# A change to a kernel

A Trainium2 kernel in raw Bass. Each change is traced through the code before it is run; then its result is given, and at the end why.

## The inputs

From the reference program:

~~~python
kernel_name = 'mk_perceiver_d2_seqx_r4_7ed8b7'
~~~

The reference program's inputs, by name, type and shape:

~~~text
x: float32 [16, 64, 256]
ctx_768: float32 [16, 1601, 192]
mask_BxS_bf1: bool [16, 64]
mask_BxS2_bf1: bool [16, 1601]
L0_xattn_Wq: float32 [256, 256]
L0_xattn_bq: float32 [256]
L0_xattn_Wk: float32 [192, 256]
L0_xattn_bk: float32 [256]
L0_xattn_Wv: float32 [192, 256]
L0_xattn_bv: float32 [256]
L0_xattn_Wo: float32 [256, 256]
L0_xattn_bo: float32 [256]
L0_attn_Wh: float32 [256, 256]
L0_attn_bh: float32 [256]
L0_attn_Wq: float32 [256, 256]
L0_attn_bq: float32 [256]
L0_attn_Wk: float32 [256, 256]
L0_attn_bk: float32 [256]
L0_attn_Wv: float32 [256, 256]
L0_attn_bv: float32 [256]
L0_attn_beta: float32 [256]
L0_attn_ln_w: float32 [256]
L0_attn_ln_b: float32 [256]
L0_attn_Wo: float32 [256, 256]
L0_attn_bo: float32 [256]
L0_ffn_gate_w: float32 [16, 256]
L0_ffn_w_gate: float32 [16, 256, 128]
L0_ffn_w_up: float32 [16, 256, 128]
L0_ffn_w_down: float32 [16, 128, 256]
L0_ffn_ws_gate: float32 [256, 128]
L0_ffn_ws_up: float32 [256, 128]
L0_ffn_ws_down: float32 [128, 256]
L1_xattn_Wq: float32 [256, 128]
L1_xattn_Wk: float32 [192, 128]
L1_xattn_Wv: float32 [192, 256]
L1_xattn_W_film_in: float32 [256, 512]
L1_xattn_b_film_in: float32 [512]
L1_xattn_W_film_out: float32 [256, 512]
L1_xattn_b_film_out: float32 [512]
L1_xattn_g_norm_in: float32 [256]
L1_xattn_b_norm_in: float32 [256]
L1_xattn_g_norm_out: float32 [256]
L1_xattn_b_norm_out: float32 [256]
L1_xattn_g_ffn: float32 [256]
L1_xattn_b_ffn: float32 [256]
L1_xattn_W1: float32 [256, 1024]
L1_xattn_b1: float32 [1024]
L1_xattn_W2: float32 [1024, 256]
L1_xattn_b2: float32 [256]
L1_xattn_log_dt: float32 [256]
L1_xattn_A_re: float32 [256, 64]
L1_xattn_A_im: float32 [256, 64]
L1_xattn_C_re: float32 [256, 64]
L1_xattn_C_im: float32 [256, 64]
L1_xattn_D_skip: float32 [256]
L1_xattn_mod_gate: float32 []
L1_attn_q_w: float32 [256, 256]
L1_attn_k_w: float32 [256, 256]
L1_attn_v_w: float32 [256, 256]
L1_attn_w1: float32 [32, 256]
L1_attn_w2: float32 [1024, 32]
L1_attn_conv_w: float32 [1024, 3]
L1_attn_bt_w: float32 [32, 256]
L1_attn_bt_b: float32 [32]
L1_attn_o_w: float32 [256, 512]
L1_attn_omega: float32 [1, 1, 1, 2]
L1_attn_phi: float32 [1, 1, 1, 2]
L1_ffn_gate_w: float32 [256, 8]
L1_ffn_w1: float32 [8, 256, 1024]
L1_ffn_w2: float32 [8, 1024, 256]
~~~

## The kernel

This version passes the check below. Parts that the changes do not touch are left out, as marked.

~~~python
from contextlib import ExitStack
import concourse.bass as bass
from concourse import mybir
ALU = mybir.AluOpType
ACT = mybir.ActivationFunctionType
AX = mybir.AxisListType
F32 = mybir.dt.float32
U32 = mybir.dt.uint32
U8 = mybir.dt.uint8
ds = bass.ds
P = 128
B, T, D = 16, 64, 256
TILES = B * T // P
KD = D // P
C, CH = 192, 96
NK = 1601
KC = -(-NK // P)
# ... lines 18 to 23 left out
class Core:
    def __init__(self, nc, ctx, ins):
        self.nc, self.ctx, self.ins = nc, ctx, ins
        self.x = ctx.enter_context(nc.sbuf_tensor("x_resident", [P, TILES, D], F32))
        self.ident = ctx.enter_context(nc.sbuf_tensor("ident", [P, P], F32))
# ... lines 29 to 37 left out
        for sem, value in waits:
# ... lines 39 to 41 left out
    def sem(self, name):
        return self.ctx.enter_context(self.nc.semaphore(name))
    def stage(self, build):
        with ExitStack() as stack:
            taken = []
            def sem(name):
                taken.append(stack.enter_context(self.nc.semaphore(name)))
                return taken[-1]
# ... lines 50 to 52 left out
            with self.nc.Block() as block:
                @block.gpsimd
                def _(pool):
                    first = 0
                    for n in range(1, len(numbers) + 1):
                        if n == len(numbers) or numbers[n] != numbers[n - 1] + 1:
                            pool.sem_clear(range(numbers[first], numbers[n - 1] + 1))
                            first = n
class Chain:
    def __init__(self, sem, eng, base=0):
        self.sem, self.eng, self.base, self.n = sem, eng, base, 0
# ... lines 64 to 70 left out
    def link(self, ins):
        self.step(ins)
        self.wait()
class LayerNorm:
    def __init__(self, core, stack, name, transposed=True, source=None, affine=None):
        self.core, self.name = core, name
        self.source, self.affine = source or core.x, affine
        nc = core.nc
        sb = lambda n, s: stack.enter_context(nc.sbuf_tensor(f"{name}_ln_{n}", s, F32))
        self.stats = sb("stats", [P, TILES, 6])
        self.mv = sb("mean_var", [P, TILES, 2])
# ... lines 82 to 106 left out
    def tensor(self, pe):
        for g in range(TILES // 2):
            pe.wait_ge(self.xn_ready, 2 * g + 2)
            for k in range(KD):
                for u in range(2):
                    last = self.core.nc.tensor.transpose(
# ... lines 113 to 159 left out
def cross_attention(core):
    nc, ins, ps, flat = core.nc, core.ins, core.psum, core.flat
    DH, PAIRS = 16, 8
    with ExitStack() as stack:
        sb = lambda n, s: stack.enter_context(nc.sbuf_tensor(f"xa_{n}", s, F32))
        sem = lambda n: core.sem(f"xa_{n}")
# ... lines 166 to 176 left out
        prob = sb("prob", [P, 2, NK])
        probT = sb("probT", [P, KC, P])
# ... lines 179 to 191 left out
        t_ps, t_act, t_dve = sem("probs_turned"), sem("probT_by_act"), sem("probT_by_dve")
# ... lines 193 to 386 left out
def linear_attention(core):
    nc, ins, ps = core.nc, core.ins, core.psum
    PAIRS = TILES // 2
    with ExitStack() as stack:
        sb = lambda n, s: stack.enter_context(nc.sbuf_tensor(f"la_{n}", s, F32))
        sem = lambda n: core.sem(f"la_{n}")
# ... lines 393 to 404 left out
        stats, mv, std = sb("stats", [P, 2, 6]), sb("mv", [P, 2, 2]), sb("std", [P, 2])
# ... lines 406 to 550 left out
def experts_top2(core):
    nc, ins, ps = core.nc, core.ins, core.psum
    E, M, SCALE = 16, 128, 2.5
    with ExitStack() as stack:
        sb = lambda n, s, t=F32: stack.enter_context(nc.sbuf_tensor(f"m2_{n}", s, t))
        sem = lambda n: core.sem(f"m2_{n}")
# ... lines 557 to 561 left out
        top, at = sb("top", [P, TILES, 8]), sb("at", [P, TILES, 8], U32)
# ... lines 563 to 646 left out
        def _(dve):
# ... lines 648 to 669 left out
            def turn(j, slot, e):
# ... lines 671 to 674 left out
                for g in range(4):
                    dve.wait_ge(y_ps, 4 * j + g + 1)
                    for t in (2 * g, 2 * g + 1):
                        w = route[:, ds(e, 1), t] if not isinstance(e, int) else route[:, e:e + 1, t]
                        last = v.scalar_tensor_tensor(core.x[:, t, :], ps[:, 4 + g, (t % 2) * D:(t % 2 + 1) * D],
# ... lines 680 to 693 left out
        self.core = core
# ... lines 695 to 780 left out
        sb = lambda n, s: stack.enter_context(nc.sbuf_tensor(f"powers_{n}", s, F32))
# ... lines 782 to 813 left out
def topk_attention(core, xn, cT, ln):
    nc, ins, ps, flat = core.nc, core.ins, core.psum, core.flat
    H, DH, PAIRS, TOP = 4, 32, 2, 32
    MASKED, TAKEN = 1e30, -3e38
    with ExitStack() as stack:
        sb = lambda n, s, t=F32: stack.enter_context(nc.sbuf_tensor(f"tk_{n}", s, t))
        sem = lambda n: core.sem(f"tk_{n}")
        wq, wkT = sb("wq", [P, KD, P]), sb("wkT", [P, C])
        qT = sb("qT", [P, TILES * P])
        qw = sb("qw", [CH, 2, H, TILES * P])
# ... lines 824 to 827 left out
        s, left = sb("scores", [P, 2, NK]), sb("left", [P, 2, NK])
# ... lines 829 to 841 left out
        t_ps, t_sb, c_ps, cs_ready, f_ps, f_sb = sem("attn_turned"), sem("attnT_ready"), sem("c_in_psum"), sem("c_scaled"), sem("c_folded"), sem("folded_ready")
# ... lines 843 to 868 left out
        def _(pool):
# ... lines 870 to 877 left out
            with pool.Fori(0, TILES) as i:
# ... lines 879 to 884 left out
                nc.gpsimd.tensor_copy(tmt[:], tmask[:, ds(2 * i, 2)]).then_inc(tmt_ready, 1)
                for u in range(4):
                    pool.wait_ge(e_done, 4 * i + u + 1)
                    nc.gpsimd.tensor_tensor(e_all[:], e_all[:], e_left[:], ALU.subtract).then_inc(a_ready, 1)
# ... lines 889 to 896 left out
        def _(pe):
# ... lines 898 to 926 left out
            def weigh(i, h, g):
# ... lines 928 to 931 left out
                for c in (KC - 1, *range(KC - 1)):
                    mm = nc.tensor.transpose(flat[0:width(c), TCOL + c * P:TCOL + (c + 1) * P],
                                             e_all[:, c * P:c * P + width(c)], core.ident[:])
                    if c in (KC - 1, KC - 2):
                        mm.then_inc(t_ps, 1)
# ... lines 937 to 957 left out
        def _(act):
# ... lines 959 to 964 left out
            for n in range(2):
                for h in range(H):
                    for c in range(2):
                        act.wait_ge(qw_ps, g + 1)
                        nc.scalar.activation(qw[:, c, h, n * 512:(n + 1) * 512], ps[0:CH, g % 4, :], ACT.Copy).then_inc(qw_sb, 1)
                        g += 1
            with act.Fori(0, TILES) as i:
                def bring(u):
# ... lines 973 to 977 left out
                    nc.scalar.activation(s[:, u % 2, :], flat[:, 0:NK], ACT.Copy).then_inc(s_sb, 1)
                def exps(u):
                    n, one = 4 * i + u, slice(u % 2, u % 2 + 1)
                    act.wait_ge(picked, n + 1)
                    act.wait_ge(t_ps, 2 * n)
# ... lines 983 to 987 left out
                    nc.scalar.activation(e_left[:], left[:, u % 2, :], ACT.Exp, bias=nmax[:, one]).then_inc(e_done, 1)
                def rest(u):
                    n = 4 * i + u
                    act.wait_ge(t_ps, 2 * n + 1)
                    nc.scalar.activation(aT[0:KLAST, KC - 1, :], ps[0:KLAST, 7, 0:P], ACT.Copy).then_inc(t_sb, 1)
                    act.wait_ge(t_ps, 2 * n + 2)
                    nc.scalar.activation(aT[:, 0:KC - 1, :].rearrange("p a b -> p (a b)"),
                                         flat[:, TCOL:TCOL + (KC - 1) * P], ACT.Copy).then_inc(t_sb, 1)
                    act.wait_ge(c_ps, n + 1)
                    act.wait_ge(scale_ready, n + 1)
                    nc.scalar.activation(cs[:], flat[:, CCOL:CCOL + C], ACT.Copy, scale=scale[:, u % 2:u % 2 + 1]).then_inc(cs_ready, 1)
                    act.wait_ge(f_ps, n + 1)
                    nc.scalar.activation(part[:, u % 2, :, ds((2 * i + u // 2) * T, T)],
                                         ps[0:CH, 4, 0:2 * T].rearrange("p (c t) -> p c t", c=2), ACT.Copy).then_inc(f_sb, 1)
# ... lines 1002 to 1012 left out
        def _(dve):
            ln.vector(dve)
            with dve.Fori(0, TILES) as i:
                for u in range(4):
# ... lines 1017 to 1019 left out
                    for r in range(TOP // 8):
                        best = top[:, u % 2, 8 * r:8 * r + 8]
                        src = s[:, u % 2, :] if r == 0 else left[:, u % 2, :]
# ... lines 1023 to 1030 left out
            nc.vector.tensor_tensor(cT[:], part[:, 0], part[:, 1], ALU.add).then_inc(c_done, 1)
def filtered_ffn(core, xn, cT, kernel):
    nc, ins, ps = core.nc, core.ins, core.psum
    HID = 1024
    NT = TILES * P
    with ExitStack() as stack:
        sb = lambda n, s: stack.enter_context(nc.sbuf_tensor(f"ff_{n}", s, F32))
        sem = lambda n: core.sem(f"ff_{n}")
# ... lines 1039 to 1050 left out
        with ExitStack() as inner:
# ... lines 1052 to 1054 left out
            def _(sp):
                for dst, n in ((params, "params"), (gate, None), (wv, "wv"), (wf, "film"), (film_bias, "film_bias"),
                               (w1, "w1"), (w2, "w2"), (b1, "b1"), (b2, "b2")):
                    src = ins["ff_" + n] if n else ins["ff_gate"].broadcast_to([P, 1])
                    sp.dma_start(dst[:], src).then_inc(w_loaded, 16)
# ... lines 1060 to 1084 left out
            def _(act):
                ln.scalar(act)
                for n in range(2):
                    for m in range(KD):
                        act.wait_ge(ct_ps, 2 * n + m + 1)
                        nc.scalar.activation(ct[:, m, n * 512:(n + 1) * 512], ps[:, 4 + 2 * n + m, :],
                                             ACT.Copy).then_inc(ct_sb, 1)
# ... lines 1092 to 1129 left out
        with ExitStack() as inner:
            block = inner.enter_context(nc.Block())
            @block.tensor
            def _(pe):
                pe.wait_ge(y_ready, 2)
                for g in range(TILES // 2):
                    for u in range(2):
                        for k in range(KD):
                            mm = nc.tensor.transpose(ps[:, g, (2 * u + k) * P:(2 * u + k + 1) * P],
                                                     y[:, k, (2 * g + u) * P:(2 * g + u + 1) * P], core.ident[:])
# ... lines 1140 to 1203 left out
def filtered_cross_attention(core):
    nc = core.nc
    with ExitStack() as stack:
        ln = LayerNorm(core, stack, "tk")
        cT = stack.enter_context(nc.sbuf_tensor("cT", [CH, 2, TILES * P], F32))
        topk_attention(core, ln.xn, cT, ln)
        filtered_ffn(core, ln.xn, cT, core.filter.kernel)
def path_attention(core):
    nc, ins, ps, flat = core.nc, core.ins, core.psum, core.flat
    G, NT = 4, TILES * P
    LEVELS = (2, 4, 8, 16, 32)
    with ExitStack() as stack:
        sb = lambda n, s: stack.enter_context(nc.sbuf_tensor(f"pa_{n}", s, F32))
        sem = lambda n: core.sem(f"pa_{n}")
        w, wb, q, k = (sb(n, [P, G, NT]) for n in ("w", "wb", "q", "k"))
        v2 = sb("v2", [P, B, P])
        wo = sb("wo", [P, KD, 2, D])
# ... lines 1221 to 1230 stand in the diff
        with ExitStack() as inner:
            ln = LayerNorm(core, inner, "pa")
            isb = lambda n, s: inner.enter_context(nc.sbuf_tensor(f"pa_{n}", s, F32))
            w1, w2 = isb("w1", [P, KD, 32]), isb("w2", [32, 2, G, P])
            w32 = isb("w32", [32, NT])
# ... lines 1236 to 1248 left out
            SLABS = [("k", k), ("q", q), ("beta", wb)]
            @block.sync
            def _(sp):
                for dst, n in ((w1, "w1"), (w2, "w2"), (conv, "conv"), (bb, "beta_bias"), (wv, "wv"), (wo, "wo")):
                    sp.dma_start(dst[:], ins["pa_" + n]).then_inc(w_loaded, 16)
# ... lines 1254 to 1256 left out
                    sp.dma_start(wsm[:, m % 2], ins["pa_" + SLABS[m // G][0]][m % G]).then_inc(slab_loaded[m % 2], 16)
            @block.gpsimd
            def _(pool):
                c = Chain(chained, pool)
                g = nc.gpsimd
# ... lines 1262 to 1272 stand in the diff
                    select(causal[rows, :], [[-1, T]], 0, 1, -1e30)
                def same_blocks(s, o):
                    c.link(g.memset(o, 1.0))
                    select(o, [[-s, P // s], [0, s]], 0, 1, 0.0)
                    select(o, [[s, P // s], [0, s]], s - 1, -1, 0.0)
# ... lines 1278 to 1293 stand in the diff
                same_blocks(16, blocks[:])
                g.memset(same[:], 0.0).then_inc(masks, 1)
            @block.tensor
            def _(pe):
# ... lines 1298 to 1334 left out
                for b in range(B):
# ... lines 1336 to 1345 left out
            def _(act):
                ln.scalar(act)
                for n in range(2):
                    act.wait_ge(l_ps, n + 1)
                    nc.scalar.activation(w32[:, n * 512:(n + 1) * 512], ps[0:32, 4 + n, :], ACT.Copy).then_inc(l_sb, 1)
                act.wait_ge(w_loaded, 6 * 16)
                m = 0
                for g in range(G):
                    for a in range(2):
                        for n in range(2):
                            act.wait_ge(r_ps, 4 * g + 2 * a + n + 1)
                            act.wait_ge(c_done, 2 * g)
                            nc.scalar.activation(raw[:, a, n * 512:(n + 1) * 512], ps[:, 2 * a + n, :],
                                                 ACT.Copy).then_inc(r_sb, 1)
                    for _ in range(3):
                        kind, dst = SLABS[m // G]
                        for n in range(2):
                            act.wait_ge(p_ps, 2 * m + n + 1)
                            o = dst[:, m % G, n * 512:(n + 1) * 512]
                            if kind == "beta":
                                nc.scalar.activation(o, ps[:, 6 + n, :], ACT.Sigmoid, bias=bb[:, m % G:m % G + 1]).then_inc(p_sb, 1)
                            else:
                                nc.scalar.activation(o, ps[:, 6 + n, :], ACT.Copy).then_inc(p_sb, 1)
# ... lines 1369 to 1375 left out
                for n in range(4):
                    act.wait_ge(v_ps, n + 1)
                    nc.scalar.activation(v2[:, 4 * n:4 * n + 4, :].rearrange("p b c -> p (b c)"), ps[:, n, :],
                                         ACT.Copy).then_inc(v_sb, 1)
            @block.vector
            def _(dve):
# ... lines 1382 to 1384 left out
                sixteens = core.ident[:].rearrange("p (a b c) -> p b a c", b=2, c=16)
                for r in range(2):
                    c.step(v.reduce_sum(pair_mask[:, r:r + 1], sixteens[:, r], AX.XY))
                by = lambda a: a.rearrange("p (b t) -> p b t", b=B)
                for g in range(G):
                    dve.wait_ge(r_sb, 4 * g + 4)
                    dve.wait_ge(n_used, g)
                    for a in range(2):
                        src, o = by(raw[:, a, :]), by(ab[:, a, :])
                        c.link(v.tensor_scalar(o, src, conv[:, a, g, 2:3], None, ALU.mult))
                        c.link(v.scalar_tensor_tensor(o[:, :, 1:T], src[:, :, 0:T - 1], conv[:, a, g, 1:2], o[:, :, 1:T],
                                                      ALU.mult, ALU.add))
                        v.scalar_tensor_tensor(o[:, :, 2:T], src[:, :, 0:T - 2], conv[:, a, g, 0:1], o[:, :, 2:T],
                                               ALU.mult, ALU.add).then_inc(c_done, 1)
                    dve.wait_ge(s_done, g + 1)
                    wide = lambda a: a.unsqueeze(1).broadcast_to([P, B, T])
# ... lines 1401 to 1406 left out
                    c.link(v.reciprocal(ab[:, 0, :], ab[:, 0, :]))
                    v.tensor_tensor(wg, wg, ab[:, 0, :], ALU.mult).then_inc(n_used, 1)
                dve.wait_ge(p_sb, 24)
                dve.wait_ge(n_used, G)
# ... lines 1411 to 1424 stand in the diff
        o = sb("o", [P, 16, 16])
# ... lines 1426 to 1436 stand in the diff
            ("logits_in_psum", "logits_ready", "max_step", "shifted", "exp_done", "sum_step", "den_ready"))
        pt_ps, pt_sb, o_ps, o_sb, ot_ps, ot_sb, y_ps, y_done = (sem(n) for n in
            ("prob_turned", "probT_ready", "o_in_psum", "o_ready", "o_turned", "oT_ready", "y_in_psum", "y_done"))
        NL = len(LEVELS)
        NI = NL - 1
        half = (slice(0, T), slice(T, P))
        with ExitStack() as inner:
            block = inner.enter_context(nc.Block())
            four = lambda m: m.unsqueeze(1).broadcast_to([P, 4, m.shape[-1]])
            strip = lambda j: slice(32 * j, 32 * j + 32)
            pairs = lambda m: m.rearrange("p (r c) -> p r c", r=2).unsqueeze(1).broadcast_to([P, 4, 2, T])
# ... lines 1448 to 1475 stand in the diff
                                pool.wait_ge(x_ps, G * (NI * b + n - 2) + g + 1)
                            g_.tensor_tensor(split(cT[:, n % 2, g]), both(mt[:, g]), pairs(levelT[:, n, :]), ALU.mult
                                             ).then_inc(level_ready, 1)
                        if n == 1:
                            if not first:
                                pool.wait_ge(log_ps, G * b)
                            for r in range(2):
                                g_.tensor_tensor(qt[:, :, r, :], q[:, :, cols],
                                                 pair_mask[:, r:r + 1].unsqueeze(2).broadcast_to([P, G, T]), ALU.mult
                                                 ).then_inc(qk_ready, 1)
                            g_.tensor_copy(kt[:], k[:, :, cols]).then_inc(qk_ready, 1)
                    g_.tensor_copy(vt[:], v2[:, ds(b, 1), :].rearrange("p a c -> p (a c)")).then_inc(vt_ready, 1)
                batch(0, True)
                with pool.Fori(1, B) as b:
                    batch(b, False)
# ... lines 1491 to 1517 stand in the diff
                def weigh(b):
                    pe.wait_ge(pt_sb, 2 * b + 2)
# ... lines 1520 to 1580 stand in the diff
                        pe.wait_ge(level_ready, G * (NL * b + NL - 1) + g + 1)
                        pe.wait_ge(first_sb, G * b + g + 1)
                        for j in range(4):
# ... lines 1584 to 1604 stand in the diff
                pe.wait_ge(ot_sb, KD * B)
                for t in range(TILES):
                    for c in range(KD):
                        for r in range(2):
                            mm = mmul(ps[:, t, 0:D], oT[:, c, r, t * P:(t + 1) * P],
                                      wo[:, c, r, :], start=(c + r == 0), stop=(c + r == 2))
                    mm.then_inc(y_ps, 1)
            @block.scalar
            def _(act):
# ... lines 1614 to 1621 stand in the diff
                    a.activation(prob[:], prob[:], ACT.Exp, bias=core.zero[:]).then_inc(e_done, 1)
# ... lines 1623 to 1656 stand in the diff
                    for g in range(G):
# ... lines 1658 to 1664 stand in the diff
                batch(B - 1, False, True)
                exponentials(B - 1)
                probs_turned(B - 1)
                out_turned(B - 1)
            @block.vector
            def _(dve):
                v = nc.vector
# ... lines 1672 to 1678 stand in the diff
                    v.tensor_reduce(mx[:], prob[:], AX.X, ALU.max).then_inc(max_step, 1)
                    dve.wait_ge(max_step, b + 1)
                    v.tensor_tensor(prob[:], prob[:], mx[:].unsqueeze(2).broadcast_to([P, 16, T]), ALU.subtract).then_inc(shifted, 1)
                def sums(b):
                    dve.wait_ge(e_done, b + 1)
                    v.tensor_reduce(den[:], prob[:], AX.X, ALU.add).then_inc(sum_step, 1)
                    dve.wait_ge(sum_step, b + 1)
                    v.reciprocal(den[:], den[:]).then_inc(den_ready, 1)
                def divide(b):
# ... lines 1688 to 1730 stand in the diff
                for step in (log_out, shift, sums, divide):
                    step(B - 1)
                for t in range(TILES):
                    dve.wait_ge(y_ps, t + 1)
                    v.tensor_tensor(core.x[:, t, :], ps[:, t, 0:D], core.x[:, t, :],
                                    ALU.add).then_inc(y_done, 1)
def expert_choice(core):
    nc, ins, ps = core.nc, core.ins, core.psum
    E, HID, CAP = 8, 1024, 16
    J, SLOTS = HID // P, B * CAP
    NT, PER = TILES * P, SLOTS // TILES
    with ExitStack() as stack:
        sb = lambda n, s, t=F32: stack.enter_context(nc.sbuf_tensor(f"ec_{n}", s, t))
        sem = lambda n: core.sem(f"ec_{n}")
# ... lines 1745 to 1750 left out
        top = sb("top", [E, B, 8])
# ... lines 1752 to 1761 left out
        pt_ps, pt_sb, slot_ready, st_ps, hot_ready, weighted = (sem(n) for n in ("p_turned", "pT_ready", "slots_ready", "slots_turned", "hot_ready", "hot_weighted"))
# ... lines 1763 to 1766 left out
        def _(sp):
            def load(e, s):
                sp.dma_start(w1[:, s], ins["ec_w1"][ds(e, 1)].rearrange("a p k n -> p (a k) n")).then_inc(e_loaded[s], 16)
                sp.dma_start(w2[:, s], ins["ec_w2"][ds(e, 1)].rearrange("a p j n -> p (a j) n")).then_inc(e_loaded[s], 16)
# ... lines 1771 to 1787 left out
        def _(pe):
            mmul = nc.tensor.matmul
# ... lines 1790 to 1792 left out
            for t in range(TILES):
                for k in range(KD):
                    mm = mmul(ps[:, 4, t * E:(t + 1) * E], ln.xnT[:, k, t * P:(t + 1) * P], wg[:, k, :],
# ... lines 1796 to 1798 left out
            for t in range(TILES):
                mm = nc.tensor.transpose(ps[0:E, 5 + t // 4, (t % 4) * P:(t % 4 + 1) * P], p[:, t, :], core.ident[:])
            mm.then_inc(pt_ps, 1)
            pe.wait_ge(slot_ready, 1)
            for t in range(TILES):
                mm = nc.tensor.transpose(ps[:, 7, t * E:(t + 1) * E], cum[:, t * P:(t + 1) * P], core.ident[0:E, 0:E])
# ... lines 1805 to 1854 left out
        def _(act):
# ... lines 1856 to 1859 left out
            for n in range(2):
                nc.scalar.activation(pT[:, n * 512:(n + 1) * 512], ps[0:E, 5 + n, :], ACT.Copy).then_inc(pt_sb, 1)
            for t in range(TILES):
                act.wait_ge(xin_ps, t + 1)
                nc.scalar.activation(xin[:, :, :, t * PER:(t + 1) * PER],
                                     ps[:, t % 4, :].rearrange("p (k e n) -> p k e n", k=KD, e=E), ACT.Copy).then_inc(xin_sb, 1)
# ... lines 1866 to 1871 left out
            for t in range(TILES):
                for n in range(2):
# ... lines 1874 to 1876 left out
                    nc.scalar.activation(hotT[:, t % 2, 4 * n:4 * n + 4, :].rearrange("p e n -> p (e n)"),
                                         ps[:, 2 * (t % 2) + n, :], ACT.Copy).then_inc(ht_sb, 1)
        @block.vector
        def _(dve):
# ... lines 1881 to 1884 left out
            logits = ps[:, 4, 0:TILES * E].rearrange("p (t e) -> p t e", e=E)
            c.link(v.tensor_reduce(red[:], logits, AX.X, ALU.max))
            v.tensor_tensor(p[:], logits, by_expert(red[:]), ALU.subtract).then_inc(shifted, 1)
# ... lines 1888 to 1891 left out
            dve.wait_ge(pt_sb, 2)
# ... lines 1893 to 1909 left out
            with dve.Fori(0, E) as e:
                for m in range(2):
                    dve.wait_ge(y_ps, 2 * e + m + 1)
                    v.tensor_copy(y[:, ds(e, 1), m, :].rearrange("p a n -> p (a n)"), ps[:, 4 + m, 0:D]).then_inc(y_sb, 1)
# ... lines 1914 to 1918 left out
        core = Core(nc, ctx, ins)
        start(core)
        core.filter = None
# ... lines 1922 to 1936 left out
def laid_out(i, np):
# ... lines 1938 to 1941 left out
    def half(a):
# ... lines 1943 to 2008 left out
def kernel(**inputs):
# ... lines 2010 to 2014 left out
    for name, a in laid_out({k: np.asarray(v) for k, v in inputs.items()}, np).items():
        a = np.ascontiguousarray(a)
        arrays[f"in_{name}"] = a
        ins[name] = nc.dram_tensor(f"in_{name}", a.shape, mybir.dt.from_np(a.dtype), kind="ExternalInput").ap()
# ... lines 2019 to 2023 left out
~~~

## The check

Each version is built for the chip and then run in the instruction-level simulator with its race detector on. The run must end, and the outputs must be finite and agree with the reference within bounds. A version can fail by a data race, a semaphore race, a deadlock, NaN or inf, wrong values, a read of memory that it has not written, or a refusal by the build. The simulator fills memory that was never written with NaN and refuses most reads of bytes that still belong to an earlier tile. The race detector takes semaphore waits and drains, with what follows from them, as order. Queue order serves between TensorE's matmuls and transposes, except in the row-tile case below; on another engine it does not order a compute instruction's write after an earlier compute instruction's read, whatever the distance. It also counts as data races, when nothing orders them, two engines on one PSUM bank and 32-partition quadrant, reads included; two matmuls from different row tiles of one tiling mode into one bank and quadrant; and two Pool instructions in which different Q7 cores both read or both write the same 16 partitions, the cores being counted from each operand's start partition. A wait on an engine's compute instruction covers its earlier compute instructions. Most reads of SBUF or PSUM bytes last written under another tensor's name are refused, padding included.

## Change 1, to the kernel above

~~~diff
--- before.py
+++ after.py
@@ -1221,10 +1221,9 @@
         upper, mincl = sb("upper", [P, P]), sb("minus_upper_incl", [P, P])
         same = sb("same_block", [P, P])
         levelT = sb("levelT", [P, len(LEVELS), P])
-        first, firstT = sb("minus_first", [P, P]), sb("minus_firstT", [P, P])
+        below_pair, firstT = sb("minus_first", [P, P]), sb("minus_firstT", [P, P])
         below, causal = sb("below", [P, T]), sb("causal", [P, T])
-        upper_c, first_c, firstT_c, ident_c = (sb(n, [P, T]) for n in
-            ("upper_compact", "minus_first_compact", "minus_firstT_compact", "ident_compact"))
+        upper_c, mincl_c = sb("upper_compact", [P, T]), sb("minus_upper_incl_compact", [P, T])
         pair_mask = sb("pair_mask", [P, 2])
         masks, chained = sem("masks"), sem("mask_step")
         proj_done = sem("projected")
@@ -1262,11 +1261,11 @@
                 select = lambda o, pattern, base, cm, fill, op=ALU.is_ge: c.link(g.affine_select(
                     out=o, in_=o, compare_op=op, fill=fill, base=base, pattern=pattern, channel_multiplier=cm))
                 c.step(g.memset(eps[:], 1e-6))
-                for o, value in ((upper, 1.0), (mincl, -1.0), (below, 1.0), (causal, 0.0), (first, 1.0)):
+                for o, value in ((upper, 1.0), (mincl, -1.0), (below, 1.0), (causal, 0.0), (below_pair, 1.0)):
                     c.link(g.memset(o[:], value))
                 select(upper[:], [[1, P]], -1, -1, 0.0)
                 select(mincl[:], [[1, P]], 0, -1, 0.0)
-                select(first[:], [[-1, P]], -1, 1, 0.0)
+                select(below_pair[:], [[-1, P]], -1, 1, 0.0)
                 for h in range(2):
                     rows = slice(T * h, T * h + T)
                     select(below[rows, :], [[-1, T]], -1, 1, 0.0)
@@ -1278,16 +1277,15 @@
                 same_blocks(2, same[:])
                 c.link(g.tensor_tensor(firstT[:], same[:], upper[:], ALU.mult))
                 c.link(g.tensor_scalar(firstT[:], firstT[:], -1.0, None, ALU.mult))
-                c.link(g.tensor_tensor(first[:], same[:], first[:], ALU.mult))
-                c.link(g.tensor_scalar(first[:], first[:], -1.0, None, ALU.mult))
+                c.link(g.tensor_tensor(below_pair[:], same[:], below_pair[:], ALU.mult))
+                c.link(g.tensor_scalar(below_pair[:], below_pair[:], -1.0, None, ALU.mult))
                 for n, s in enumerate(LEVELS):
                     m = levelT[:, n, :]
                     same_blocks(2 * s, m)
                     c.link(g.tensor_tensor(m, m, same[:], ALU.subtract))
                     c.link(g.tensor_tensor(same[:], m, same[:], ALU.add))
                     c.link(g.tensor_tensor(m, m, upper[:], ALU.mult))
-                c.link(g.tensor_tensor(mincl[:], mincl[:], same[:], ALU.mult))
-                for compact, full in ((upper_c, upper), (first_c, first), (firstT_c, firstT), (ident_c, core.ident)):
+                for compact, full in ((upper_c, upper), (mincl_c, mincl)):
                     for h in range(2):
                         rows = slice(T * h, T * h + T)
                         c.link(g.tensor_copy(compact[rows, :], full[rows, rows]))
@@ -1411,14 +1409,14 @@
                 v.scalar_tensor_tensor(wb[:], wb[:], 2.0, w[:], ALU.mult, ALU.mult).then_inc(b_done, 1)
         mt = sb("mt", [P, G, 4, T])
         cT = sb("cT", [P, 2, G, 4, P])
-        inv, invT, x = sb("inv", [P, G, 4, T]), sb("invT", [P, G, 4, T]), sb("x", [P, G, 4, T])
-        invT_bd, x_bd = sb("invT_bd", [P, G, 4, 2, T]), sb("x_bd", [P, G, 4, 2, T])
-        moving = sb("moving", [P, 4, G, T])
+        inv, invT, x = (sb(n, [P, G, 4, P]) for n in ("inv", "invT", "x"))
+        moving = sb("moving", [P, 2, G, 2, T])
         wt, wbt, qt = (sb(n, [P, G, 2, T]) for n in ("wt", "wbt", "qt"))
         kt, vt = sb("kt", [P, G, T]), sb("vt", [P, P])
         rhs, sol = sb("rhs", [P, G, 4, T]), sb("sol", [P, G, 4, T])
         y, z = sb("y", [P, G, 4, T]), sb("z", [P, G, 4, T])
-        qwn = sb("qwn", [P, G, 4, P])
+        qw = sb("qw", [P, G, 4, T])
+        qwn = sb("qwn", [P, G, 4, 2, T])
         prob = sb("prob", [P, 16, T])
         mx, den = sb("mx", [P, 16]), sb("den", [P, 16])
         probT = sb("probT", [P, 8, P])
@@ -1426,11 +1424,11 @@
         oT = sb("oT", [P, KD, 2, NT])
         zeroed, moving_ready, w_bd, qk_ready, vt_ready = (sem(n) for n in
             ("zeroed", "moving_ready", "w_block_diagonal", "qk_ready", "vt_ready"))
-        m_ps, m_sb, inv_step, start_sb, bd_start = (sem(n) for n in
-            ("m_in_psum", "m_ready", "inv_step", "start_ready", "bd_start_ready"))
-        qr_ps, qr_sb, level_ready = sem("qw_rhs_in_psum"), sem("qw_rhs_ready"), sem("level_ready")
-        x_ps, x_sb, bd_by_act, t_ps, inv_sb, t_done = (sem(n) for n in
-            ("x_in_psum", "x_ready", "bd_by_act", "inv_in_psum", "inv_ready", "inv_update_done"))
+        mq_ps, mq_sb, mr_ps, mr_sb, qwn_sb = (sem(n) for n in
+            ("mt_qw_in_psum", "mt_qw_ready", "m_rhs_in_psum", "m_rhs_ready", "qwn_ready"))
+        inv_step, start_sb, level_ready = sem("inv_step"), sem("start_ready"), sem("level_ready")
+        x_ps, x_sb, t_ps, inv_sb, t_done = (sem(n) for n in
+            ("x_in_psum", "x_ready", "inv_in_psum", "inv_ready", "inv_update_done"))
         first_ps, first_sb, z_ps, z_sb, w_ps, sol_sb = (sem(n) for n in
             ("first_in_psum", "first_ready", "z_in_psum", "z_ready", "second_in_psum", "sol_ready"))
         log_ps, log_sb, max_step, shifted, e_done, sum_step, den_ready = (sem(n) for n in
@@ -1448,28 +1446,29 @@
             both = lambda m: m.unsqueeze(2).broadcast_to([P, 4, 2, T])
             split = lambda m: m.rearrange("p j (r c) -> p j r c", r=2)
             lo = lambda n: ps[:, n, 0:4 * T].rearrange("p (j c) -> p j c", j=4)
-            hi = lambda n: ps[:, n, 4 * T:8 * T].rearrange("p (j c) -> p j c", j=4)
+            bank = lambda n: ps[:, n, :].rearrange("p (j c) -> p j c", j=4)
+            kind = lambda n, a: ps[:, n, :].rearrange("p (j a c) -> p a j c", j=4, a=2)[:, a]
             @block.gpsimd
             def _(pool):
                 g_ = nc.gpsimd
-                g_.memset(invT_bd[:], 0.0).then_inc(zeroed, 1)
-                g_.memset(x_bd[:], 0.0).then_inc(zeroed, 1)
+                g_.memset(qwn[:], 0.0).then_inc(zeroed, 1)
                 def batch(b, first):
                     cols = ds(b * T, T)
                     pool.wait_ge(moving_ready, b + 1)
-                    for n, dst in enumerate((wt, wbt)):
+                    for dst, src in ((wt, moving[:, 1, :, 0, :]), (wbt, moving[:, 0, :, 0, :])):
                         for r in range(2):
-                            g_.tensor_tensor(dst[:, :, r, :], moving[:, n],
+                            g_.tensor_tensor(dst[:, :, r, :], src,
                                              pair_mask[:, r:r + 1].unsqueeze(2).broadcast_to([P, G, T]), ALU.mult
                                              ).then_inc(w_bd, 1)
                     for g in range(G):
-                        pool.wait_ge(m_sb, 2 * (G * b + g + 1))
-                        g_.tensor_tensor(inv[:, g], inv[:, g], four(ident_c[:]), ALU.add)
-                        g_.tensor_tensor(invT[:, g], mt[:, g], four(firstT_c[:]), ALU.mult).then_inc(inv_step, 1)
+                        pool.wait_ge(mq_sb, 2 * (G * b + g) + 1)
+                        g_.tensor_tensor(split(invT[:, g]), both(mt[:, g]), pairs(firstT[:]), ALU.mult).then_inc(inv_step, 1)
                         g_.tensor_tensor(split(cT[:, 0, g]), both(mt[:, g]), pairs(levelT[:, 0, :]), ALU.mult
                                          ).then_inc(level_ready, 1)
                         pool.wait_ge(inv_step, G * b + g + 1)
-                        g_.tensor_tensor(invT[:, g], invT[:, g], four(ident_c[:]), ALU.add).then_inc(start_sb, 1)
+                        g_.tensor_tensor(invT[:, g], invT[:, g], four(core.ident[:]), ALU.add)
+                        pool.wait_ge(mr_sb, 2 * (G * b + g) + 1)
+                        g_.tensor_tensor(inv[:, g], inv[:, g], four(core.ident[:]), ALU.add).then_inc(start_sb, 1)
                     for n in range(1, NL):
                         for g in range(G):
                             if n >= 2:
@@ -1491,27 +1490,30 @@
             @block.tensor
             def _(pe):
                 mmul = nc.tensor.matmul
-                def strips(at, left, right, done=None):
+                def strips(at, left, right, done):
                     for g in range(G):
                         for j in range(4):
-                            mm = mmul(ps[:, j, at + g * T:at + (g + 1) * T],
-                                      left[strip(j), g, :, :].rearrange("p a t -> p (a t)"), moving[strip(j), right, g, :],
-                                      start=True, stop=True)
-                            if g == G - 1 and done:
+                            mm = mmul(ps[:, at + j, g * P:(g + 1) * P],
+                                      left[strip(j), g, :, :].rearrange("p a t -> p (a t)"),
+                                      moving[strip(j), right, g, :, :].rearrange("p a t -> p (a t)"), start=True, stop=True)
+                            if g == G - 1:
                                 mm.then_inc(done, 1)
-                def logits(b):
+                def logits(b, last=False):
                     pe.wait_ge(qk_ready, 3 * b + 3)
                     pe.wait_ge(sol_sb, G * b + G)
+                    pe.wait_ge(qwn_sb, b + 1)
                     for g in range(G):
+                        if not last:
+                            pe.wait_ge(mq_sb, 2 * (G * (b + 1) + g + 1))
                         for j in range(4):
-                            at = ps[:, 4 + g, j * T:(j + 1) * T]
+                            at = ps[:, g, j * T:(j + 1) * T]
                             mmul(at, qt[strip(g), j, :, :].rearrange("p a t -> p (a t)"), kt[strip(g), j, :], start=True, stop=False)
-                            mm = mmul(at, qwn[:, g, j, :], sol[:, g, j, :], start=False, stop=True)
+                            mm = mmul(at, qwn[:, g, j].rearrange("p a t -> p (a t)"), sol[:, g, j, :], start=False, stop=True)
                         mm.then_inc(log_ps, 1)
                 def turn_probs(b):
                     pe.wait_ge(e_done, b + 1)
                     for c in range(8):
-                        mm = nc.tensor.transpose(ps[:, 6 + c // 4, (c % 4) * P:(c % 4 + 1) * P],
+                        mm = nc.tensor.transpose(ps[:, 2 + c // 4, (c % 4) * P:(c % 4 + 1) * P],
                                                  prob[:, 2 * c:2 * c + 2, :].rearrange("p a j -> p (a j)"), core.ident[:])
                         if c % 4 == 3:
                             mm.then_inc(pt_ps, 1)
@@ -1520,61 +1522,63 @@
                     pe.wait_ge(vt_ready, b + 1)
                     for c in range(8):
                         for e in range(2):
-                            mm = mmul(ps[:, 6 + e, c * 16:(c + 1) * 16], probT[T * e:T * e + T, c, :],
+                            mm = mmul(ps[:, 2 + e, c * 16:(c + 1) * 16], probT[T * e:T * e + T, c, :],
                                       vt[T * e:T * e + T, c * 16:(c + 1) * 16], start=True, stop=True)
                     mm.then_inc(o_ps, 1)
                 def turn_out(b):
                     pe.wait_ge(o_sb, 2 * b + 2)
                     for c in range(KD):
-                        mm = nc.tensor.transpose(ps[:, 6, c * P:(c + 1) * P],
+                        mm = nc.tensor.transpose(ps[:, 3, c * P:(c + 1) * P],
                                                  o[:, 8 * c:8 * c + 8, :].rearrange("p a j -> p (a j)"), core.ident[:])
                     mm.then_inc(ot_ps, 1)
                 def batch(b, first):
                     pe.wait_ge(moving_ready, b + 1)
                     pe.wait_ge(w_bd, 4 * b + 4)
-                    strips(0, wt, 1)
-                    strips(4 * T, wbt, 0, m_ps)
+                    strips(0, wt, 0, mq_ps)
+                    if not first:
+                        pe.wait_ge(sol_sb, G * b)
+                    strips(4, wbt, 1, mr_ps)
                     if not first:
                         logits(b - 1)
-                    pe.wait_ge(m_sb, 2 * (G * b + G))
-                    strips(0, wt, 2)
-                    strips(4 * T, wbt, 3, qr_ps)
                     for n in range(NI):
                         for g in range(G):
                             pe.wait_ge(level_ready, G * (NL * b + n) + g + 1)
                             if n == 0:
-                                pe.wait_ge(qr_sb, 2 * (G * b + g + 1))
                                 pe.wait_ge(start_sb, G * b + g + 1)
+                                if first:
+                                    pe.wait_ge(mq_sb, 2 * (g + 1))
+                                else:
+                                    pe.wait_ge(log_sb, G * (b - 1) + g + 1)
                             else:
                                 pe.wait_ge(inv_sb, (NI - 1) * G * b + G * (n - 1) + g + 1)
+                                if not first and g == 2 and n < 3:
+                                    pe.wait_ge((pt_sb, o_sb)[n - 1], 2 * b)
+                                if not first and g == 3 and n == 3:
+                                    pe.wait_ge(ot_sb, KD * b)
                             for j in range(4):
-                                mm = mmul(ps[:, g, j * T:(j + 1) * T], cT[:, n % 2, g, j, :], inv[:, g, j, :],
+                                mm = mmul(ps[:, g, j * P:(j + 1) * P], cT[:, n % 2, g, j, :], inv[:, g, j, :],
                                           start=True, stop=True)
                             mm.then_inc(x_ps, 1)
                         for g in range(G):
-                            c, s = 4 + g % 2, G * (NI * b + n) + g
+                            c, s = 4 + 2 * (g % 2), G * (NI * b + n) + g
                             pe.wait_ge(x_sb, s + 1)
-                            pe.wait_ge(bd_by_act, s + 1)
-                            if n == 0:
-                                pe.wait_ge(bd_start, G * b + g + 1)
-                                if not first and g == 0:
-                                    pe.wait_ge(log_sb, G * b)
                             if n or g >= 2:
                                 pe.wait_ge(t_done, s - 1)
+                            elif g == 0:
+                                pe.wait_ge(mr_sb, 2 * G * (b + 1))
                             if n < NI - 1:
                                 for j in range(4):
-                                    mmul(ps[:, c, j * T:(j + 1) * T], invT_bd[:, g, j].rearrange("p a t -> p (a t)"),
-                                         x[:, g, j, :], start=True, stop=True)
+                                    mmul(ps[:, c, j * P:(j + 1) * P], invT[:, g, j, :], x[:, g, j, :], start=True, stop=True)
                             for j in range(4):
-                                mm = mmul(ps[:, c, (4 + j) * T:(5 + j) * T], x_bd[:, g, j].rearrange("p a t -> p (a t)"),
-                                          invT[:, g, j, :], start=True, stop=True)
+                                mm = mmul(ps[:, c + 1, j * P:(j + 1) * P], x[:, g, j, :], invT[:, g, j, :],
+                                          start=True, stop=True)
                             mm.then_inc(t_ps, 1)
                         if not first:
                             (turn_probs, weigh, turn_out, lambda _: None)[n](b - 1)
                     for g in range(G):
                         pe.wait_ge(t_done, G * (NI * b + NI - 1) + g + 1)
                         for j in range(4):
-                            mm = mmul(ps[:, g, j * T:(j + 1) * T], invT_bd[:, g, j].rearrange("p a t -> p (a t)"),
+                            mm = mmul(ps[:, g, j * T:(j + 1) * T], invT[:, g, j, :],
                                       rhs[:, g, j, :], start=True, stop=True)
                         mm.then_inc(first_ps, 1)
                     for g in range(G):
@@ -1584,21 +1588,17 @@
                             mm = mmul(ps[:, g, (4 + j) * T:(5 + j) * T], cT[:, (NL - 1) % 2, g, j, :], y[:, g, j, :],
                                       start=True, stop=True)
                         mm.then_inc(z_ps, 1)
-                    if not first:
-                        pe.wait_ge(ot_sb, KD * b)
                     for g in range(G):
                         pe.wait_ge(z_sb, G * b + g + 1)
-                        if g >= 2:
-                            pe.wait_ge(sol_sb, G * b + g - 1)
                         for j in range(4):
-                            mm = mmul(ps[:, 4 + g % 2, j * T:(j + 1) * T], invT_bd[:, g, j].rearrange("p a t -> p (a t)"),
+                            mm = mmul(ps[:, 4 + g, j * T:(j + 1) * T], invT[:, g, j, :],
                                       z[:, g, j, :], start=True, stop=True)
                         mm.then_inc(w_ps, 1)
-                pe.wait_ge(zeroed, 2)
+                pe.wait_ge(zeroed, 1)
                 batch(0, True)
                 with pe.Fori(1, B) as b:
                     batch(b, False)
-                logits(B - 1)
+                logits(B - 1, last=True)
                 turn_probs(B - 1)
                 weigh(B - 1)
                 turn_out(B - 1)
@@ -1614,8 +1614,8 @@
                 a = nc.scalar
                 flatter = lambda m: m.rearrange("p j c -> p (j c)")
                 def move(b):
-                    for n, src in enumerate((w, wb, q, k)):
-                        mv = a.activation(moving[:, n], src[:, :, ds(b * T, T)], ACT.Copy)
+                    for n, src in enumerate((wb, q, w, k)):
+                        mv = a.activation(moving[:, n // 2, :, n % 2, :], src[:, :, ds(b * T, T)], ACT.Copy)
                     mv.then_inc(moving_ready, 1)
                 def exponentials(b):
                     act.wait_ge(shifted, b + 1)
@@ -1623,34 +1623,33 @@
                 def probs_turned(b):
                     for c in range(2):
                         act.wait_ge(pt_ps, 2 * b + c + 1)
-                        a.activation(flatter(probT[:, 4 * c:4 * c + 4, :]), ps[:, 6 + c, :], ACT.Copy).then_inc(pt_sb, 1)
+                        a.activation(flatter(probT[:, 4 * c:4 * c + 4, :]), ps[:, 2 + c, :], ACT.Copy).then_inc(pt_sb, 1)
                 def out_turned(b):
                     act.wait_ge(ot_ps, b + 1)
                     for c in range(KD):
                         a.activation(oT[:, c, :, ds(b * T, T)],
-                                     ps[:, 6, c * P:(c + 1) * P].rearrange("p (r i) -> p r i", r=2),
+                                     ps[:, 3, c * P:(c + 1) * P].rearrange("p (r i) -> p r i", r=2),
                                      ACT.Copy).then_inc(ot_sb, 1)
                 def batch(b, first, last):
                     for n in range(NI):
                         for g in range(G):
-                            if n == 0:
-                                act.wait_ge(start_sb, G * b + g + 1)
-                            else:
-                                act.wait_ge(t_done, G * (NI * b + n - 1) + g + 1)
-                            a.activation(invT_bd[half[1], g, :, 1, :], invT[half[1], g], ACT.Copy).then_inc(bd_by_act, 1)
                             act.wait_ge(x_ps, G * (NI * b + n) + g + 1)
-                            if n < NI - 1:
-                                a.activation(flatter(x[:, g]), ps[:, g, 0:4 * T], ACT.Copy)
+                            a.activation(flatter(x[:, g]), ps[:, g, :], ACT.Copy).then_inc(x_sb, 1)
+                        if n == 0:
+                            if not first:
+                                act.wait_ge(log_ps, G * b)
+                            act.wait_ge(mq_sb, 2 * G * (b + 1))
                             for r in range(2):
-                                mv = a.activation(x_bd[half[r], g, :, r, :], lo(g)[half[r]], ACT.Copy)
-                            mv.then_inc(x_sb, 1)
+                                mv = a.activation(qwn[half[r], :, :, r, :], qw[half[r]], ACT.Copy)
+                            mv.then_inc(qwn_sb, 1)
                         if n == 1 and not last:
-                            act.wait_ge(qr_ps, G * b + G)
+                            act.wait_ge(mr_ps, G * b + G)
                             move(b + 1)
-                        if not first and n < 2:
-                            (exponentials, probs_turned)[n](b - 1)
-                    if not first:
-                        out_turned(b - 1)
+                        if not first and n == 0:
+                            exponentials(b - 1)
+                            probs_turned(b - 1)
+                        if not first and n == 2:
+                            out_turned(b - 1)
                     for g in range(G):
                         act.wait_ge(first_ps, G * b + g + 1)
                         a.activation(flatter(y[:, g]), ps[:, g, 0:4 * T], ACT.Copy).then_inc(first_sb, 1)
@@ -1658,7 +1657,7 @@
                         act.wait_ge(z_ps, G * b + g + 1)
                         a.activation(flatter(z[:, g]), ps[:, g, 4 * T:8 * T], ACT.Copy).then_inc(z_sb, 1)
                 move(0)
-                act.wait_ge(zeroed, 2)
+                act.wait_ge(zeroed, 1)
                 batch(0, True, False)
                 with act.Fori(1, B - 1) as b:
                     batch(b, False, False)
@@ -1672,7 +1671,7 @@
                 def log_out(b):
                     for g in range(G):
                         dve.wait_ge(log_ps, G * b + g + 1)
-                        v.scalar_tensor_tensor(prob[:, 4 * g:4 * g + 4, :], lo(4 + g), 0.25, four(causal[:]),
+                        v.scalar_tensor_tensor(prob[:, 4 * g:4 * g + 4, :], lo(g), 0.25, four(causal[:]),
                                                ALU.mult, ALU.add).then_inc(log_sb, 1)
                 def shift(b):
                     dve.wait_ge(log_sb, G * b + G)
@@ -1688,43 +1687,33 @@
                     dve.wait_ge(den_ready, b + 1)
                     dve.wait_ge(o_ps, b + 1)
                     for e in range(2):
-                        v.tensor_tensor(o[:, e::2, :], ps[:, 6 + e, 0:P].rearrange("p (h c) -> p h c", h=8),
+                        v.tensor_tensor(o[:, e::2, :], ps[:, 2 + e, 0:P].rearrange("p (h c) -> p h c", h=8),
                                         den[:, e::2].unsqueeze(2).broadcast_to([P, 8, 16]), ALU.mult).then_inc(o_sb, 1)
                 def batch(b, first):
                     for g in range(G):
-                        dve.wait_ge(m_ps, G * b + g + 1)
-                        v.tensor_tensor(mt[:, g], lo(g), four(upper_c[:]), ALU.mult).then_inc(m_sb, 1)
-                        v.tensor_tensor(inv[:, g], hi(g), four(first_c[:]), ALU.mult).then_inc(m_sb, 1)
+                        dve.wait_ge(mq_ps, G * b + g + 1)
+                        v.tensor_tensor(mt[:, g], kind(g, 0), four(upper_c[:]), ALU.mult).then_inc(mq_sb, 1)
+                        v.tensor_tensor(qw[:, g], kind(g, 1), four(mincl_c[:]), ALU.mult).then_inc(mq_sb, 1)
+                    for g in range(G):
+                        dve.wait_ge(mr_ps, G * b + g + 1)
+                        v.tensor_tensor(split(inv[:, g]), both(kind(4 + g, 0)), pairs(below_pair[:]), ALU.mult).then_inc(mr_sb, 1)
+                        v.tensor_tensor(rhs[:, g], kind(4 + g, 1), four(below[:]), ALU.mult).then_inc(mr_sb, 1)
                     if not first:
                         log_out(b - 1)
-                    for g in range(G):
-                        dve.wait_ge(qr_ps, G * b + g + 1)
-                        v.tensor_tensor(split(qwn[:, g]), both(lo(g)), pairs(mincl[:]), ALU.mult).then_inc(qr_sb, 1)
-                        v.tensor_tensor(rhs[:, g], hi(g), four(below[:]), ALU.mult).then_inc(qr_sb, 1)
-                    if not first:
                         shift(b - 1)
-                    for g in range(G):
-                        dve.wait_ge(start_sb, G * b + g + 1)
-                        v.tensor_copy(invT_bd[half[0], g, :, 0, :], invT[half[0], g]).then_inc(bd_start, 1)
                     for n in range(NI):
                         for g in range(G):
-                            c = 4 + g % 2
+                            c = 4 + 2 * (g % 2)
                             dve.wait_ge(t_ps, G * (NI * b + n) + g + 1)
                             if n < NI - 1:
-                                v.tensor_tensor(inv[:, g], inv[:, g], lo(c), ALU.subtract).then_inc(inv_sb, 1)
-                                v.tensor_tensor(invT[:, g], invT[:, g], hi(c), ALU.subtract)
-                            else:
-                                v.tensor_tensor(invT_bd[half[1], g, :, 1, :], invT_bd[half[1], g, :, 1, :], hi(c)[half[1]],
-                                                ALU.subtract)
-                            v.tensor_tensor(invT_bd[half[0], g, :, 0, :], invT_bd[half[0], g, :, 0, :], hi(c)[half[0]],
-                                            ALU.subtract).then_inc(t_done, 1)
-                        if not first and n in (0, 2):
-                            (sums if n == 0 else divide)(b - 1)
+                                v.tensor_tensor(inv[:, g], inv[:, g], bank(c), ALU.subtract).then_inc(inv_sb, 1)
+                            v.tensor_tensor(invT[:, g], invT[:, g], bank(c + 1), ALU.subtract).then_inc(t_done, 1)
+                        if not first and n < 2:
+                            (sums, divide)[n](b - 1)
                     for g in range(G):
                         dve.wait_ge(first_sb, G * b + g + 1)
                         dve.wait_ge(w_ps, G * b + g + 1)
-                        v.tensor_tensor(sol[:, g], y[:, g], lo(4 + g % 2), ALU.subtract).then_inc(sol_sb, 1)
-                dve.wait_ge(zeroed, 2)
+                        v.tensor_tensor(sol[:, g], y[:, g], lo(4 + g), ALU.subtract).then_inc(sol_sb, 1)
                 batch(0, True)
                 with dve.Fori(1, B) as b:
                     batch(b, False)
~~~

### Trace

1. The diff, in order.
 - Masks: `first` becomes `below_pair`. `first_c`, `firstT_c` and `ident_c` go, `mincl_c` comes, and the `mincl *= same` product is dropped.
 - Buffers: `inv`, `invT`, `x` become [P,G,4,P]; `invT_bd`, `x_bd` go. `moving` is [P,2,G,2,T]; `qw` is new; `qwn` is [P,G,4,2,T].
 - Semaphores: `mq_*`, `mr_*`, `qwn_sb` replace `m_*`, `qr_*`, `bd_*`.
 - Pool: one memset of `qwn`; full-width `invT`/`inv` starts.
 - PE: strips use banks 0-3 (wt) and 4-7 (wbt); logits use banks 0-3; probs and output use banks 2-3; updates use banks 4-7.
 - ACT: whole `x` copy, `qwn` halves, moved `exponentials`, `probs_turned`, `out_turned`.
 - DVE: new evacuation and update order.

2. Masks. `mincl` is -1 where column >= row. `mincl_c` takes the diagonal 64×64 block of each half, giving the inclusive upper mask per half, and `qwn` supplies the block-diagonal zeros. `same`, built up through 32·2=64, was the half-block mask, so dropping the product loses nothing. `pairs(below_pair)` and `pairs(firstT)` carry the pair-block mask and zero the off-diagonal halves. The final `g.memset(same[:], 0.0)` still follows linked readers.

3. Space. Per partition, `inv`, `invT`, `x` grow from 12 to 24 KiB; `invT_bd` and `x_bd` return 16 KiB; `qw` adds 4 KiB; two compact masks go (512 B). The net is slightly below zero, so growth is no concern. The names `first` and `first_c` are not read in the printed remainder; `batch(b, first)` is a parameter.

4. Strip shapes. `left[strip(j), g]` is K=32, M=128; `moving[strip(j), right, g]` flattens to N=128. Bank `at+j`, columns g·128, 512 B each: four g fill 2 KiB. Row tile j owns bank `at+j`, so row tiles write separate banks. But `mm.then_inc(done)` comes only at g=3, once per j, so `mq_ps` 4b+j+1 means bank j holds all four g for strip j. DVE reads bank g with `kind(g, 0)`, where the j axis in the bank is the strip's g index. This permutation also stood in the old `lo(g)`; names `[:, g, j]` are head = group j, strip g. Logits use `qt[strip(g), j]`, which agrees.

5. Products. Old: `strips(0, wt, 1)` is wt·wb, upper mask, so mt; `strips(wbt, 0)` is wbt·w into inv; `(wt, 2)` is wt·q; `(wbt, 3)` is wbt·k. New `move` order (wb,q,w,k): moving[:,0]=(wb,q), moving[:,1]=(w,k). strips(0,wt,0) gives wb,q; strips(4,wbt,1) gives w,k. Pool takes wt from moving[:,1,:,0]=w and wbt from moving[:,0,:,0]=wb. All match.

6. Is the `inv` start right? `both(kind(4+g,0))` has shape [P,4,2,T]; `pairs(below_pair)` masks it to block diagonal and strict lower pairs with sign -1. Adding `core.ident` gives the identity's diagonal beside those pairs. Pool's `inv` waits for `mr_sb` 2(Gb+g)+1, the inv write. `invT`: product, `inv_step`, wait Gb+g+1, add identity, then `start_sb` on the later `inv` add. A wait on that covers earlier Pool work.

7. Update algebra. x = cT.T @ inv; the first update is invT.T @ x = inv·x, subtracted from inv; the second is x.T @ invT, subtracted from invT. Old code computed the same with block-diagonal operands. In the last round (n=NI-1=3) only invT is updated. `first` uses invT as lhsT, giving inv @ rhs. Consistent.

8. PE bank waits, bank 0-3. Strips at batch b≥1 overwrite banks 0-3, last read by DVE/ACT in b-1: `y` reads (first_sb) and `z` reads (z_sb). PE's w matmuls waited on `z_sb` for every g, and z follows y on ACT with z waits covering earlier. Closed. Strips into 4-7: `pe.wait_ge(sol_sb, G*b)` covers DVE's reads of 4+g. Before that, the wt strips only touch 0-3. In b=0, the prior block ends them.

9. Does wt strips into banks 0-3 also clear `turn_out` in bank 3? ACT's `out_turned(b-1)` precedes y on ACT; closed. Logits g at bank g wait `mq_sb` 2(G(b+1)+g+1), where the callee's b is b-1: 2(Gb+g+1), both reads of bank g done. With last=True, banks 0-3 were left by z reads. Closed.
 Row tiles in a logits bank: `qt[strip(g)]` K=32 at row g, then K=128; both write one bank with order start, then accumulate. That pairing is unchanged from the old code, and the 128-row tile is another mode sharing the rows, not a different row tile of one mode.

10. x matmul, n=0, bank g: waits `log_sb` G(b-1)+g+1, which is log_out(b-1) of bank g. n≥1 into bank g: previous x read by ACT was awaited through `x_sb`. Then n=0's tail runs turn_probs into banks 2, 3: ACT's x reads at n=0 all awaited. n=1, g=2: wait `pt_sb` 2b (probs_turned of both banks), closing g=3 as well. weigh(b-1) after n=1: banks 2, 3, x reads awaited. n=2: `o_sb` 2b, closed. turn_out after n=2 into bank 3, n=3 g=3: `ot_sb` KD·b=2b, closed.

11. Update banks c=4+2(g%2), c+1. n=0 g=0 waits `mr_sb` 2G(b+1): all 4-7 read. g≥2 or n>0: `t_done` s-1 covers s-2's. Then w into 4+g follows `t_done` for all g, awaited at the `first` matmuls. Good.

12. Deadlock: is order consistent on ACT? n=0: x copies; then wait `log_ps` G·b and `mq_sb` 2G(b+1), write qwn, then exponentials(b-1), probs_turned(b-1).
 logits(b-1) on PE wait `qwn_sb` b, which was incremented in batch b-1: fine. In batch b, ACT waits `log_ps` Gb, done before x. `exponentials(b-1)` wait `shifted` b: DVE shift before its updates. ACT's `probs_turned` waits `pt_ps` from turn_probs, after PE's n=0 updates, which need `x_sb` (given) and DVE `t_done`; DVE is in n=0 updates. turn_probs needs e_done. Closed. PE n=1 g=2 waits pt_sb, given after; x copies n=1 come after. out_turned in n=2 after x copies: needs turn_out after PE n=2, needing `o_sb` for weigh: DVE divide at n=1 needs o_ps from weigh after PE n=1; PE n=2 g=2 waits o_sb. DVE sums needs e_done. No cycle.

13. mq/DVE order: DVE does mq, mr, then log_out. PE logits wait sol and mq. mr strips need sol_sb G·b, all from batch b-1. Fine.

14. SBUF reuse. `inv` written by DVE at b: last readers were PE x matmuls of b-1, before t_ps/w_ps awaited. `qw` written at b≥1 by DVE: last reader is ACT's qwn at b-1, covered by DVE waiting `first_sb` of b-1. `mt` rewritten: last Pool reads in cT (NL-1) precede level_ready, awaited by PE z, then w_ps. `moving` rewritten by ACT at n=1: waits `mr_ps` for PE; Pool's reads precede w_bd, awaited by PE. `invT` written by Pool at b: PE w readers of b-1; Pool waits `mq_sb`, from DVE after w_ps. `rhs`: first_ps through first_sb. `x` rewritten by ACT at n+1: readers awaited through x_ps, since PE's x matmuls at n+1 follow its updates. `prob` rewritten by log_out(b-1): turn_probs(b-2) read it before pt_ps, o_ps awaited by divide. `probT` rewritten at n=0 of b: weigh(b-2) completed before later PE work ACT awaited.

15. `qwn` at b: zeroing via `zeroed` 1, awaited by ACT; PE also. DVE no longer waits, and touches neither. The qwn reader, logits(b-1), is covered by `log_ps` G·b. `qw` readers follow `mq_sb`. The removed `half` uses persist in ACT's qwn.

16. Pool-core hazard: `invT` add then `inv` add use all partitions from 0, one core per slice. Pool's `cT[:,0]` writes at b: last reader is PE n=2 of b-1 for slot 0, or z if (NL-1)%2=0, and `mq_sb` follows w_ps. Inside batch, unchanged waits on `x_ps` stand.

17. DVE pair: `both(kind(...))` is a PSUM AP [P,4,T] with step 128, unsqueezed to 4 dims; inputs are one PSUM and one SBUF mask, legal. Within n, `inv` subtract following `inv_sb` prior round: DVE same-engine read-after-write is separated by PE's t_ps wait, whose x depends on inv_sb; invT likewise through t_done before t_ps? PE at round n+1, g waits `t_done` s-1, i.e. up to index s-2 in zero base, covering s-4. Closed. First DVE `inv` read: start_sb awaited by PE before x_ps, t_ps. PE reads invT at n≥1 under the same t_done wait.

18. Forecast: no fault found. The riskiest new access is PE's reuse of banks 2-3 for logits, probabilities and x in turn, closed by `pe.wait_ge((pt_sb, o_sb)[n - 1], 2 * b)` and the `ot_sb` wait. The full-width products keep finite values, so a pass is expected.

Verdict before the run: it passes the check (chance of passing: 77 in 100).

### Result

The version passed the check.

## Why change 1 passed

A near version deadlocked:

~~~text
DeadlockException: Deadlock detected!
simulate(): machine quiescent with 25 timeline(s) still parked — deadlock:
  Core 0: PE waits for ACT, ACT waits for PE.
  The program has branches, so an instruction said to be still to come may never run.
  Core 0: PE is stuck at I-6455 (Matmult, kernel.py:1559): pa_probT_ready (Sem148) is 0 and must be >= 2. ACT I-7044 (Activation, kernel.py:1626) would add 1, but comes 13 instructions after I-7013, where ACT is stuck; 5 more 
~~~

From that version to this one:

~~~diff
--- before.py
+++ after.py
@@ -1646,6 +1646,9 @@
                             act.wait_ge(mr_ps, G * b + G)
                             move(b + 1)
-                        if not first and n < 3:
-                            (exponentials, probs_turned, out_turned)[n](b - 1)
+                        if not first and n == 0:
+                            exponentials(b - 1)
+                            probs_turned(b - 1)
+                        if not first and n == 2:
+                            out_turned(b - 1)
                     for g in range(G):
                         act.wait_ge(first_ps, G * b + g + 1)
~~~

The likeliest break is the new sharing of banks 2 and 3. Probabilities are turned into them after round n=0, so PE may not overwrite bank 2 with round n=1's x until ACT has copied them out: `if not first and g == 2 and n < 3: pe.wait_ge((pt_sb, o_sb)[n - 1], 2 * b)`. That wait precedes `mm.then_inc(x_ps, 1)` for n=1, g=2.

In the near version `(exponentials, probs_turned, out_turned)[n](b - 1)` puts `probs_turned` after ACT's four n=1 copies, each behind `act.wait_ge(x_ps, ...)`. PE waits for `probs_turned`; ACT waits for PE's x.

The message fits: PE waits for `pa_probT_ready` >= 2, which is 2·b at b=1, at 0, and I-7044, which would add 1, lies behind I-7013. The message does not print I-7013's wait; likely it is that `x_ps` wait for g=2.

This version calls `probs_turned` under `n == 0`, before any n=1 copy. `turn_probs` needs only n=0 work and `e_done`, so the increments come. `out_turned` stays at n=2, ahead of the `ot_sb` wait at n=3, g=3. In the kernel before the change, probabilities used banks 6 and 7 and the x matmuls had no such wait. The deciding rule, each queue's order with its blocking waits, comes from the code.

The trace in hindsight. The forecast was right. Step 12 decided it: it places `probs_turned` before the n=1 x copies and finds "No cycle", which is the difference from the near version; step 10 closes the reuse of banks 2 and 3.

One false step: step 1 lists "moved `exponentials`", but both versions call it at n=0. Only `probs_turned` (n=1 to n=0) and `out_turned` (after the loop to n=2) move. Nothing rests on it.

The space sum recounts: +12 −16 +4 KiB, less 512 B. The pass settles, for the simulator, step 9's 32-row and 128-row pairing in one bank and step 17's PSUM operand; neither was run on a chip.

To carry over. When a change moves intermediates into PSUM banks that a later round reuses, check that the evacuation releasing the bank stands, on its engine's queue, before any wait for the matmul that this release holds back.
